# A change to a kernel

A Trainium2 kernel in raw Bass. Each change is traced through the code before it is run; then its result is given, and at the end why.

## The inputs

From the reference program:

~~~python
kernel_name = 'mk_cond_seq_d1_seqx_r2_fe01f2'
~~~

The reference program's inputs, by name, type and shape:

~~~text
x: float32 [2, 2048, 512]
cond_1024: float32 [2, 512]
mask_BxSxSx11_ik0: int32 [2, 2048, 2048, 11]
L0_cond_W_self: float32 [512, 1024]
L0_cond_b_self: float32 [512]
L0_cond_w_bias: float32 [11]
L0_cond_b_bias: float32 []
L0_cond_Wq: float32 [2, 512, 512]
L0_cond_bq: float32 [2, 512]
L0_cond_Wk: float32 [2, 512, 512]
L0_cond_bk: float32 [2, 512]
L0_cond_Wout: float32 [2, 16, 32, 512]
L0_cond_bout: float32 [2, 512]
~~~

## The kernel

This version passes the check below. Parts that the changes do not touch are left out, as marked.

~~~python
from contextlib import ExitStack
import concourse.bass as bass
from concourse import mybir
F32 = mybir.dt.float32
F32R = mybir.dt.float32r
I32 = mybir.dt.int32
ALU = mybir.AluOpType
ACT = mybir.ActivationFunctionType
AX_X = mybir.AxisListType.X
P = 128
B = 2
F = 512
H = 16
DH = F // H
NG = 20
ND = 2
L = 11
DM = ND * NG
HM = H * DM
HALF = HM // 2
KC = F // P
TPG = 4
HPG = 3
NB = (H + HPG - 1) // HPG
BK = HPG * DM
BF = HPG * DH
Z_ROW = BK
VB_Z = 2 * DM
VB_K = VB_Z + 4
NEG = -9000000000000000.0
HUGE = 3.0e38
SCALE = float(DH) ** -0.5
C_BSELF = 0
C_BQ = C_BSELF + KC
C_BK = C_BQ + ND * KC
C_Q = C_BK + ND * KC
C_WB = C_Q + KC * B
C_BB = C_WB + L
NCOLS = C_BB + 1
def build(nc, x, xT, x20, adj, wselfT, w1, wqT, wkT, woT, cols, bout, out):
    G = x.shape[0]
    GPB = G // B
    N20 = B * NG
    with ExitStack() as ctx:
        def sb(name, shape, dt=F32):
            return ctx.enter_context(nc.sbuf_tensor(name, shape, dt))
        def sem(name):
            return ctx.enter_context(nc.semaphore(name))
        def sems(name, n):
# ... lines 50 to 61 stand in the diff
        ident = sb("ident", [P, P])
# ... lines 63 to 90 stand in the diff
        expd = m_flat[:, HM:2 * HM]
        wT = m_flat[:, 2 * HM:2 * HM + NB * P]
        outb = m_flat[:, 2 * HM + NB * P:2 * HM + NB * P + 2 * F].rearrange("p (s n) -> p s n", s=2)
        xT_sb = sb("xT_sb", [P, TPG, KC, P])
        xh = sb("xh", [P, TPG, KC, P], F32R)
        xl = sb("xl", [P, TPG, KC, P], F32R)
        x_sb = sb("x_sb", [P, TPG, F])
        rowsum = sb("rowsum", [P, TPG])
        rs_junk = sb("rs_junk", [P, F])
        adj_sb = sb("adj_sb", [P, TPG, L, DM], I32)
        vb = sb("vb", [P, TPG, DM])
        cond = sb("cond", [P, TPG, DM])
        negvb = sb("negvb", [P, TPG, DM])
        cap = sb("cap", [P, TPG, DM])
        vbn = sb("vbn", [P, TPG, P])
        vbT = sb("vbT", [P, 2, P], F32R)
        mx = sb("mx", [P, H * ND])
        den = sb("den", [P, H * ND])
        rden = sb("rden", [P, H * ND])
        w = sb("w", [P, NB, P])
        def ps(name, shape):
            return ctx.enter_context(nc.psum_tensor(name, shape, F32))
        lgP = ps("lgP", [P, 2, 512])
# ... lines 114 to 133 stand in the diff
        vbtr_done = sem("vbtr_done")
        xT_in, x_in = sems("xT_in", TPG), sems("x_in", TPG)
        adj_in, adj_used = sem("adj_in"), sem("adj_used")
        xh_ready, xl_ready, rowsum_ready, z_ready = sem("xh_ready"), sem("xl_ready"), sem("rowsum_ready"), sem("z_ready")
        vb_step, vb_ready, cap_ready = sem("vb_step"), sem("vb_ready"), sem("cap_ready")
        lg_done, self_done = sem("lg_done"), sems("self_done", TPG)
        masked, max_ready, shifted, exp_ready = sem("masked"), sem("max_ready"), sem("shifted"), sem("exp_ready")
        den_ready, rden_ready, w_ready = sem("den_ready"), sem("rden_ready"), sem("w_ready")
        tr_done, tr_copied = sem("tr_done"), sem("tr_copied")
        pv_done, fin_ready, stored = sem("pv_done"), sem("fin_ready"), sems("stored", 2)
        W_STEPS = 3
        TR_COPIES = 2
        VB_STEPS = L + 3
        LABELS = (0, 2, 7, 9, L)
        def raw(n):
            t = xT_sb[:, :, :, :].rearrange("p a b c -> p (a b c)") if n % 4 < 2 else \
                x_sb[:, :, :].rearrange("p a b -> p (a b)")
            return t[:, (n % 2) * 2 * F:(n % 2 + 1) * 2 * F].rearrange("p (c n) -> p c n", c=2)
# ... lines 152 to 187 stand in the diff
                sp.dma_start(x_sb[:, k, :], x[0, k]).then_inc(x_in[k], 16)
            sp.wait_ge(vblk_zeroed, 1)
            sp.wait_ge(crow_ready, 2)
# ... lines 191 to 213 stand in the diff
                for k in range(TPG):
                    if more:
                        sp.wait_ge(xl_ready, TPG * i + k + 1)
                        sp.dma_start(xT_sb[:, k, :, :], xT[i + 1, k]).then_inc(xT_in[k], 16)
                    sp.wait_ge(fin_ready, TPG * i + k + 1)
                    sp.dma_start(out[i, k], outb[:, k % 2, :]).then_inc(stored[k % 2], 16)
                    if more:
                        sp.dma_start(x_sb[:, k, :], x[i + 1, k]).then_inc(x_in[k], 16)
                    if more_adj and k == TPG - 2:
                        sp.wait_ge(adj_used, i + 2)
                        sp.dma_start(adj_sb[:, :, :, :], adj[i + 2]).then_inc(adj_in, 16)
            turn(0, True, True)
            with sp.Fori(1, G - 2) as i:
# ... lines 227 to 229 left out
            for s in range(2):
                sp.wait_ge(stored[s], 16 * G * TPG // 2)
        @block.tensor
        def _(pe):
            def mm(o, a, b, start, stop):
                return nc.tensor.matmul(o, a, b, start=start, stop=stop, skip_group_check=True)
            pe.wait_ge(x20_in, 16)
            pe.wait_ge(consts_ready, 3)
            for c in range(KC):
                last = nc.tensor.transpose(auxP[0][:, c * N20:(c + 1) * N20], x20_sb[:, c * P:(c + 1) * P],
                                           ident[0:N20, 0:N20])
            last.then_inc(x20T_done, 1)
            pe.wait_ge(vcqx_ready, 2)
            for c in range(KC):
                last = mm(auxP[1][:, 0:N20], ones[:, :], vcq[:, c, 0:N20], c == 0, c == KC - 1)
            last.then_inc(sum20_done, 1)
            def passes(o, pairs):
                for n, (a_hi, a_lo, b_hi, b_lo) in enumerate(pairs):
                    mm(o, a_hi, b_hi, n == 0, False)
# ... lines 249 to 339 stand in the diff
                pe.wait_ge(xl_ready, t + 1)
                free(pe, masked, t)
                s = k % TPG
                for c in range(KC):
                    for a, g in ((xh, g_hi), (xh, g_lo), (xl, g_hi)):
                        for h in range(2):
                            mm(lgP[:, h, 0:HALF], a[:, s, c, :], g[:, b, c, h * HALF:(h + 1) * HALF],
                               c == 0 and a is xh and g is g_hi, False)
                if not first:
                    free(pe, vbT_ready, t - 1)
                for h in range(2):
                    last = mm(lgP[:, h, 0:HALF], vbT[0:VB_K, k % 2, :], rep[0:VB_K, b, h * HALF:(h + 1) * HALF],
                              False, True)
                last.then_inc(lg_done, 1)
            def self_rows(i, k, first=False):
                t = TPG * i + k
                if not first:
                    free(pe, fin_ready, t - 1)
                s = k % TPG
                for c in range(KC):
                    for a, g in ((xh, ws_hi), (xh, ws_lo), (xl, ws_hi)):
                        last = mm(outP[k % 2][:, :], a[:, s, c, :], g[:, c, :],
                                  c == 0 and a is xh and g is ws_hi, False)
                last.then_inc(self_done[s], 1)
            def turned(i, k):
# ... lines 365 to 367 left out
                for e in range(NB):
                    last = nc.tensor.transpose(trP[:, e // 4, (e % 4) * P:(e % 4 + 1) * P], w[:, e, :], ident[:, :])
                last.then_inc(tr_done, 1)
            def turned_vb(i, k):
# ... lines 372 to 374 left out
                pe.wait_ge(vb_ready, i2 + 1)
                pe.wait_ge(z_ready, t + 1)
                nc.tensor.transpose(auxP[0][:, 0:P], vbn[:, s2, :], ident[:, :]).then_inc(vbtr_done, 1)
            def values(i, k, b):
                t = TPG * i + k
                pe.wait_ge(tr_copied, TR_COPIES * t + TR_COPIES)
                for e in range(NB):
                    n = min(BF, F - e * BF)
# ... lines 383 to 395 stand in the diff
                for k in range(TPG):
                    more = not (last and k == TPG - 1)
                    if more:
                        i1, _ = slot_of(i, k + 1)
# ... lines 400 to 412 left out
        def _(act):
            def split_hi(i, k):
# ... lines 415 to 417 left out
                nc.scalar.activation(xh[:, s, :, :], xT_sb[:, s, :, :], ACT.Copy).then_inc(xh_ready, 1)
                act.wait_ge(x_in[s], 16 * i2 + 16)
                free(act, rowsum_ready, TPG * i + k)
                nc.scalar.activation(rs_junk[:, :], x_sb[:, s, :], ACT.Copy,
                                     accum_out=rowsum[:, s:s + 1]).then_inc(rowsum_ready, 1)
            def upper(first, end):
                for n in range(first, end):
                    act.wait_ge(raw_in[n % 4], 16 * (n // 4) + 16)
                    nc.scalar.activation(pieces[n][1], raw(n), ACT.Copy).then_inc(part_hi, 1)
            def copy_m(n):
                act.wait_ge(m_done, n + 1)
                nc.scalar.activation(m_sb[:, n, :], foldP[n % 4], ACT.Copy).then_inc(m_ready, 1)
# ... lines 430 to 479 stand in the diff
                free(act, w_ready, W_STEPS * t)
                nc.scalar.activation(expd, logit, ACT.Exp).then_inc(exp_ready, 1)
            exponentials(0, 0)
            def turn(i, last):
                for k in range(TPG):
# ... lines 485 to 487 left out
                    nc.scalar.activation(wT[:, 0:4 * P], trP[:, 0, :], ACT.Copy).then_inc(tr_copied, 1)
                    nc.scalar.activation(wT[:, 4 * P:NB * P], trP[:, 1, 0:2 * P], ACT.Copy).then_inc(tr_copied, 1)
                    if not (last and k >= TPG - 2):
                        act.wait_ge(vbtr_done, t + 1)
                        act.wait_ge(lg_done, t + 1)
                        nc.scalar.activation(vbT[:, k % 2, :], auxP[0][:, 0:P], ACT.Copy).then_inc(vbT_ready, 1)
# ... lines 494 to 502 left out
        def _(dve):
            nc.vector.memset(vcq[:, 0:KC, N20:N20 + B], 0.0).then_inc(vcqx_ready, 1)
            nc.vector.memset(keyblk[:, :, :, :, :], 0.0).then_inc(keyblk_zeroed, 1)
            dve.wait_ge(x20T_done, 1)
            nc.vector.tensor_copy(vcq[:, 0:KC, 0:N20], auxP[0][:, 0:KC * N20].rearrange("p (c n) -> p c n", c=KC))\
                .then_inc(vcqx_ready, 1)
            dve.wait_ge(sum20_done, 1)
            nc.vector.tensor_scalar(z20[:, :], auxP[1][:, 0:N20], 0.0, None, ALU.not_equal).then_inc(z20_ready, 1)
            dve.wait_ge(cols_in, 16)
            q_cols = cols_sb[:, C_Q:C_Q + KC * B].rearrange("p (c b) -> p c b", b=B)
            dve.wait_ge(z20_ready, 1)
            nc.vector.tensor_tensor(
                vcq[:, KC:2 * KC, 0:N20].rearrange("p c (b m) -> p c b m", b=B),
# ... lines 516 to 545 stand in the diff
                ins.then_inc(vb_step, 1)
                dve.wait_ge(vb_step, VB_STEPS * i + step)
            def edge_bias(i, first, end):
                if first == 0:
                    dve.wait_ge(adj_in, 16 * i + 16)
                    link(nc.vector.tensor_scalar(vb[:, :, :], adj_l[0], w_bias[0], cols_sb[:, C_BB:C_BB + 1],
                                                 ALU.mult, ALU.add), i, 1)
                for j in range(max(first, 1), end):
                    link(nc.vector.scalar_tensor_tensor(vb[:, :, :], adj_l[j], w_bias[j], vb[:, :, :],
                                                        ALU.mult, ALU.add), i, j + 1)
            def edge_rows(i):
                link(nc.vector.tensor_copy(vbn[:, :, 0:DM].bitcast(F32R), vb[:, :, :]), i, L + 1)
                nc.vector.tensor_tensor(vbn[:, :, DM:2 * DM].bitcast(F32R), vb[:, :, :], vbn[:, :, 0:DM],
                                        ALU.subtract).then_inc(vb_ready, 1)
            def edge_cap(i):
                ins = nc.vector.tensor_reduce(cond[:, :, :], adj_sb[:, :, :, :].rearrange("p t l m -> p t m l"),
                                              AX_X, ALU.add)
                link(ins, i, L + 2)
                nc.vector.tensor_scalar(negvb[:, :, :], vb[:, :, :], NEG, None, ALU.add).then_inc(adj_used, 1)
            def edge_cap_in(i):
                link(nc.vector.tensor_scalar(cond[:, :, :], cond[:, :, :], 0.0, HUGE, ALU.is_gt, ALU.mult), i, L + 3)
                dve.wait_ge(adj_used, i + 1)
                nc.vector.tensor_tensor(cap[:, :, :], negvb[:, :, :], cond[:, :, :], ALU.add).then_inc(cap_ready, 1)
            def row_flags(i, k):
                i2, s = slot_of(i, k)
                dve.wait_ge(rowsum_ready, TPG * i + k + 1)
                nc.vector.tensor_scalar(vbn[:, s, VB_Z:VB_Z + 2], rowsum[:, s:s + 1].to_broadcast([P, 2]),
                                        0.0, None, ALU.not_equal).then_inc(z_ready, 1)
            def shift(i, k):
# ... lines 575 to 577 left out
                nc.vector.tensor_tensor(
                    logit.rearrange("p (a h n) -> p a h n", a=2, n=DM),
                    lgP[:, :, 0:HALF].rearrange("p a (h n) -> p a h n", n=DM),
                    cap[:, k, :].unsqueeze(1).unsqueeze(1).to_broadcast([P, 2, H // 2, DM]),
                    ALU.min).then_inc(masked, 1)
                dve.wait_ge(masked, t + 1)
                soft = logit.rearrange("p (g m) -> p g m", m=NG)
                nc.vector.tensor_reduce(mx[:, :], soft, AX_X, ALU.max).then_inc(max_ready, 1)
                dve.wait_ge(max_ready, t + 1)
                nc.vector.tensor_tensor(soft, soft, mx[:, :].unsqueeze(2).to_broadcast([P, H * ND, NG]),
                                        ALU.subtract).then_inc(shifted, 1)
            def weigh(i, k):
                t = TPG * i + k
                dve.wait_ge(exp_ready, t + 1)
                nc.vector.tensor_reduce(den[:, :], expd.rearrange("p (g m) -> p g m", m=NG), AX_X, ALU.add)\
# ... lines 593 to 598 left out
                nf = full // NG
                nc.vector.tensor_tensor(
                    w[:, 0:NB - 1, 0:BK].rearrange("p e (g m) -> p e g m", m=NG),
                    expd[:, 0:full].rearrange("p (e g m) -> p e g m", e=NB - 1, m=NG),
                    rden[:, 0:nf].rearrange("p (e g) -> p e g", e=NB - 1).unsqueeze(3)
                    .to_broadcast([P, NB - 1, BK // NG, NG]), ALU.mult).then_inc(w_ready, 1)
                nc.vector.tensor_tensor(
                    w[:, NB - 1, 0:HM - full].rearrange("p (g m) -> p g m", m=NG),
                    expd[:, full:HM].rearrange("p (g m) -> p g m", m=NG),
                    rden[:, nf:].unsqueeze(2).to_broadcast([P, H * ND - nf, NG]), ALU.mult).then_inc(w_ready, 1)
                nc.vector.tensor_scalar(w[:, :, Z_ROW:Z_ROW + 1], rowsum[:, k:k + 1].unsqueeze(1)
                                        .to_broadcast([P, NB, 1]), 0.0, None, ALU.not_equal).then_inc(w_ready, 1)
            def finish(i, k):
                t = TPG * i + k
                dve.wait_ge(pv_done, t + 1)
                dve.wait_ge(x_in[k], 16 * i + 16)
                free(dve, stored[k % 2], 16 * (2 * i + k // 2))
                nc.vector.scalar_tensor_tensor(outb[:, k % 2, :], outP[k % 2][:, :], 0.0, x_sb[:, k, :],
                                               ALU.max, ALU.add).then_inc(fin_ready, 1)
# ... lines 618 to 627 stand in the diff
                r = slice(h * DH, (h + 1) * DH)
# ... lines 629 to 635 stand in the diff
            dve.wait_ge(crow_ready, 1)
            nc.vector.tensor_tensor(crow[:, :], crow[:, :], bout_sb[:, 1, :], ALU.add).then_inc(crow_ready, 1)
            dve.wait_ge(qc_done, 1)
            qcP = trP[:, 0, 0:ND * KC * 4].rearrange("p (c n) -> p c n", n=4)
            nc.vector.tensor_copy(qc[:, :, 0:B], qcP[:, :, 0:B]).then_inc(qc_ready, 1)
            nc.vector.tensor_tensor(qc[:, :, B:B + 1], qcP[:, :, B:B + 1],
# ... lines 642 to 661 stand in the diff
            row_flags(0, 2)
            def turn(i, last):
                for k in range(TPG):
                    more = not (last and k == TPG - 1)
# ... lines 666 to 668 left out
                    if not last and k < 2:
                        edge_bias(i + 1, LABELS[2 * k], LABELS[2 * k + 1])
# ... lines 671 to 675 left out
                    if not last and k < 2:
                        edge_bias(i + 1, LABELS[2 * k + 1], LABELS[2 * k + 2])
                    if not last and k == 1:
                        dve.wait_ge(vbtr_done, TPG * i + 2)
                        edge_rows(i + 1)
                    if not last and k == 2:
                        edge_cap(i + 1)
                        edge_cap_in(i + 1)
# ... lines 684 to 688 left out
        def _(pool):
            nc.gpsimd.memset(ident[:, :], 0.0).then_inc(consts_ready, 1)
            nc.gpsimd.memset(ones[:, :], 1.0).then_inc(consts_ready, 1)
            pool.wait_ge(consts_ready, 1)
            nc.gpsimd.affine_select(out=ident[:, :], in_=ident[:, :], compare_op=ALU.not_equal, fill=1.0, base=0,
                                    pattern=[[-1, P]], channel_multiplier=1).then_inc(consts_ready, 1)
            nc.gpsimd.memset(bout_sb[:, :, :], 0.0).then_inc(bout_zeroed, 1)
            nc.gpsimd.memset(vbn[:, :, VB_Z:VB_K], 1.0).then_inc(vbn_set, 1)
            nc.gpsimd.memset(vbn[:, :, VB_K:P], 0.0).then_inc(vbn_set, 1)
            nc.gpsimd.memset(rep_f, 0.0).then_inc(rep_step, 1)
            for part in range(2):
                pool.wait_ge(rep_step, part + 1)
                nc.gpsimd.affine_select(out=rep_f, in_=rep_f, compare_op=ALU.not_equal, fill=1.0,
                                        base=-part * DM, pattern=[[0, H], [-1, DM]], channel_multiplier=1)\
                    .then_inc(rep_step, 1)
            pool.wait_ge(rep_step, 3)
            for b in range(B):
                nc.gpsimd.tensor_copy(rep[:, b, :], rep_f).then_inc(rep_ready, 1)
# ... lines 707 to 710 left out
            def split_lo(i, k):
                i2, s = slot_of(i, k)
                pool.wait_ge(xh_ready, TPG * i + k + 1)
                free(pool, self_done[s], i2)
                nc.gpsimd.tensor_tensor(xl[:, s, :, :], xT_sb[:, s, :, :], xh[:, s, :, :].bitcast(F32),
                                        ALU.subtract).then_inc(xl_ready, 1)
# ... lines 717 to 728 left out
def kernel(**inputs):
# ... lines 730 to 735 left out
    adj = arr("mask_BxSxSx11_ik0")
# ... lines 737 to 766 left out
~~~

## The check

Each version is built for the chip and then run in the instruction-level simulator with its race detector on. The run must end, and the outputs must be finite and agree with the reference within bounds. A version can fail by a data race, a semaphore race, a deadlock, NaN or inf, wrong values, a read of memory that it has not written, or a refusal by the build. The simulator fills memory that was never written with NaN and refuses most reads of bytes that still belong to an earlier tile. The race detector takes semaphore waits and drains, with what follows from them, as order. Queue order serves between TensorE's matmuls and transposes, except in the row-tile case below; on another engine it does not order a compute instruction's write after an earlier compute instruction's read, whatever the distance. It also counts as data races, when nothing orders them, two engines on one PSUM bank and 32-partition quadrant, reads included; two matmuls from different row tiles of one tiling mode into one bank and quadrant; and two Pool instructions in which different Q7 cores both read or both write the same 16 partitions, the cores being counted from each operand's start partition. A wait on an engine's compute instruction covers its earlier compute instructions. Most reads of SBUF or PSUM bytes last written under another tensor's name are refused, padding included.

## Change 1, to the kernel above

~~~diff
--- before.py
+++ after.py
@@ -50,12 +50,12 @@
             return [sem(f"{name}{j}") for j in range(n)]
         ws_hi = sb("ws_hi", [P, KC, F], F32R)
         ws_lo = sb("ws_lo", [P, KC, F], F32R)
-        w2_hi = sb("w2_hi", [P, KC, F], F32R)
-        w2_lo = sb("w2_lo", [P, KC, F], F32R)
         w1_hi = sb("w1_hi", [P, KC, F], F32R)
         w1_lo = sb("w1_lo", [P, KC, F], F32R)
-        wq_hi = sb("wq_hi", [P, KC, F], F32R)
-        wq_lo = sb("wq_lo", [P, KC, F], F32R)
+        wq0_hi = sb("wq0_hi", [P, KC, F], F32R)
+        wq0_lo = sb("wq0_lo", [P, KC, F], F32R)
+        w2_sb = sb("w2_sb", [P, KC, F])
+        wo0_sb = sb("wo0_sb", [P, KC, F])
         g_hi = sb("g_hi", [P, B, KC, HM], F32R)
         g_lo = sb("g_lo", [P, B, KC, HM], F32R)
         cols_sb = sb("cols_sb", [P, NCOLS])
@@ -63,28 +63,29 @@
         ones = sb("ones", [P, P])
         x20_sb = sb("x20_sb", [N20, F])
         vcq = sb("vcq", [P, 2 * KC, N20 + B])
-        vcq_hi = sb("vcq_hi", [P, 2 * KC, N20 + B], F32R)
-        vcq_lo = sb("vcq_lo", [P, 2 * KC, N20 + B], F32R)
-        rows_a = sb("rows_a", [N20 + B, ND, F])
+        vT = sb("vT", [P, ND, KC, N20])
+        v_rows = sb("v_rows", [N20, ND, F])
         rows_q = sb("rows_q", [B + 1, ND, F])
         crow = sb("crow", [B + 1, F])
         z20 = sb("z20", [P, N20])
         s20T = sb("s20T", [P, KC, N20 + B + 1])
-        s20T_hi = sb("s20T_hi", [P, KC, N20 + B + 1], F32R)
-        s20T_lo = sb("s20T_lo", [P, KC, N20 + B + 1], F32R)
+        cT_hi = sb("cT_hi", [P, KC, B + 1], F32R)
+        cT_lo = sb("cT_lo", [P, KC, B + 1], F32R)
         keyblk = sb("keyblk", [P, ND * KC, B, 4, NG])
         qc = sb("qc", [P, ND * KC, B + 1])
         rep = sb("rep", [P, B, HM], F32R)
         vblk = sb("vblk", [P, B, F])
         bout_sb = sb("bout_sb", [B + 1, ND, F])
         m_sb = sb("m_sb", [P, ND * KC, F])
-        def as_wk(t):
+        def two_weights(t):
             return t[:, :, :, :].rearrange("p a b c -> p (a b c)")[:, 0:ND * KC * F]\
                 .rearrange("p (d c n) -> p d c n", d=ND, c=KC)
         gc_hi, gc_lo = (t[0:B + 1, :, :].rearrange("p a b -> p (a b)")[:, 0:B * HM]
-                        .rearrange("p (b n) -> p b n", b=B) for t in (wq_hi, wq_lo))
-        wk_hi, wk_lo = as_wk(g_hi), as_wk(g_lo)
-        wo_hi, wo_lo = (w2_hi, w1_hi), (w2_lo, w1_lo)
+                        .rearrange("p (b n) -> p b n", b=B) for t in (wq0_hi, wq0_lo))
+        wk_sb = two_weights(g_hi)
+        wq1 = two_weights(g_lo)
+        wq_hi, wq_lo = (wq0_hi[:, :, :], wq1[:, 0]), (wq0_lo[:, :, :], wq1[:, 1])
+        wo_sb = (wo0_sb, w2_sb)
         m_flat = m_sb[:, :, :].rearrange("p a b -> p (a b)")
         rep_f = m_flat[:, (ND * KC - 2) * F:(ND * KC - 2) * F + HM]
         logit = m_flat[:, 0:HM]
@@ -114,20 +115,20 @@
         outP = [ps("outP0", [P, 512]), ps("outP1", [P, 512])]
         trP = ps("trP", [P, 2, 512])
         auxP = [ps("auxP0", [P, 512]), ps("auxP1", [P, 512])]
-        foldP = [lgP[:, 0, :], lgP[:, 1, :], outP[0][:, :], outP[1][:, :]]
+        foldP = [outP[0][:, :], lgP[:, 0, :], lgP[:, 1, :], outP[1][:, :]]
         x20_in, cols_in, bout_in = sem("x20_in"), sem("cols_in"), sem("bout_in")
         raw_in, part_hi, part_lo = sems("raw_in", 4), sem("part_hi"), sem("part_lo")
+        w2_in, wk_in, wo_in = sem("w2_in"), sem("wk_in"), sem("wo_in")
         consts_ready, keyblk_zeroed, bout_zeroed = sem("consts_ready"), sem("keyblk_zeroed"), sem("bout_zeroed")
         vbn_set, w_set, vblk_zeroed = sem("vbn_set"), sem("w_set"), sem("vblk_zeroed")
         x20T_done, vcqx_ready, sum20_done, z20_ready, vcq_ready = (
             sem("x20T_done"), sem("vcqx_ready"), sem("sum20_done"), sem("z20_ready"), sem("vcq_ready"))
-        s20_done, s20_ready = sem("s20_done"), sem("s20_ready")
-        rows_ready, s20T_done, s20T_set, qrow_done, qrow_ready, krow_done, krow_ready = (
-            sem("rows_ready"), sem("s20T_done"), sem("s20T_set"), sem("qrow_done"), sem("qrow_ready"),
-            sem("krow_done"), sem("krow_ready"))
+        s20T_done, s20T_ready, cT_ready = sem("s20T_done"), sem("s20T_ready"), sem("cT_ready")
+        qrow_done, qrow_ready = sem("qrow_done"), sem("qrow_ready")
         m_done, m_ready = sem("m_done"), sem("m_ready")
         k_done, key_ready, qc_done, qc_ready = sem("k_done"), sem("key_ready"), sem("qc_done"), sem("qc_ready")
         fold_done, fold_hi, fold_lo = sem("fold_done"), sem("fold_hi"), sem("fold_lo")
+        vT_done, vT_ready = sem("vT_done"), sem("vT_ready")
         v_done, v_ready, crow_done, crow_ready = sem("v_done"), sem("v_ready"), sem("crow_done"), sem("crow_ready")
         vblk_in, rep_in, rep_ready, rep_step = sem("vblk_in"), sem("rep_in"), sem("rep_ready"), sem("rep_step")
         vb01_done, vb01_ready, vbT_ready = sem("vb01_done"), sem("vb01_ready"), sem("vbT_ready")
@@ -152,36 +153,41 @@
         def halves(dram, hi, lo):
             return [(dram[a * P:(a + 2) * P, :].rearrange("(c p) n -> p c n", p=P), hi[:, a:a + 2, :], lo[:, a:a + 2, :])
                     for a in range(0, KC, 2)]
-        pieces = halves(wselfT[0:F], ws_hi, ws_lo) + halves(wselfT[F:2 * F], w2_hi, w2_lo)
+        w1_pieces, wq0_pieces = halves(w1, w1_hi, w1_lo), halves(wqT[0], wq_hi[0], wq_lo[0])
+        pieces = [w1_pieces[0], wq0_pieces[0], w1_pieces[1], wq0_pieces[1]]
+        M0_PARTS = len(pieces)
+        pieces += halves(wselfT[0:F], ws_hi, ws_lo)
         WS_PARTS = len(pieces)
-        pieces += halves(w1, w1_hi, w1_lo) + halves(wqT[0], wq_hi, wq_lo)
-        WQ0_PARTS = len(pieces)
-        pieces += halves(wkT[0], wk_hi[:, 0], wk_lo[:, 0]) + halves(wkT[1], wk_hi[:, 1], wk_lo[:, 1])
-        WK_PARTS = len(pieces)
-        pieces += halves(woT[0], wo_hi[0], wo_lo[0])
-        WO0_PARTS = len(pieces)
-        pieces += halves(wqT[1], wq_hi, wq_lo)
-        WQ1_PARTS = len(pieces)
-        pieces += halves(woT[1], wo_hi[1], wo_lo[1])
+        pieces += halves(wqT[1], wq_hi[1], wq_lo[1])
+        def whole(dram):
+            return dram.rearrange("(c p) n -> p c n", p=P)
         def slot_of(i, k):
             return i + k // TPG, k % TPG
         def free(eng, s, n):
             if not (isinstance(n, int) and n <= 0):
                 eng.wait_ge(s, n)
+        folds = [(ic, c) for ic in (KC, *range(KC)) for c in range(KC)]
+        MIDDLE = 7
+        vb01P = trP[:, 0, 256:256 + 2 * P]
         block = ctx.enter_context(nc.Block())
         @block.sync
         def _(sp):
             sp.dma_start(x20_sb[:, :], x20).then_inc(x20_in, 16)
             sp.dma_start(cols_sb[:, :], cols).then_inc(cols_in, 16)
             for n, (src, _, _) in enumerate(pieces):
+                if n == M0_PARTS:
+                    sp.dma_start(w2_sb[:, :, :], whole(wselfT[F:2 * F])).then_inc(w2_in, 16)
                 if n >= 4:
                     sp.wait_ge(part_lo, n - 3)
                 sp.dma_start(raw(n), src).then_inc(raw_in[n % 4], 16)
-                if n == WQ0_PARTS:
-                    sp.dma_start(adj_sb[:, :, :, :], adj[0]).then_inc(adj_in, 16)
-                if n == WK_PARTS:
-                    sp.wait_ge(bout_zeroed, 1)
-                    sp.dma_start(bout_sb[B:B + 1, :, :], bout).then_inc(bout_in, 16)
+            for d in range(ND):
+                sp.dma_start(wk_sb[:, d], whole(wkT[d]).bitcast(F32R)).then_inc(wk_in, 16)
+            sp.dma_start(adj_sb[:, :, :, :], adj[0]).then_inc(adj_in, 16)
+            sp.dma_start(wo_sb[0][:, :, :], whole(woT[0])).then_inc(wo_in, 16)
+            sp.wait_ge(bout_zeroed, 1)
+            sp.dma_start(bout_sb[B:B + 1, :, :], bout).then_inc(bout_in, 16)
+            sp.wait_ge(s20T_done, 1)
+            sp.dma_start(wo_sb[1][:, :, :], whole(woT[1])).then_inc(wo_in, 16)
             sp.wait_ge(part_lo, len(pieces))
             for k in range(TPG):
                 sp.dma_start(xT_sb[:, k, :, :], xT[0, k]).then_inc(xT_in[k], 16)
@@ -191,23 +197,21 @@
             for b in range(B):
                 sp.dma_start(vblk[Z_ROW:Z_ROW + 1, b, :], crow[b:b + 1, :]).then_inc(vblk_in, 16)
                 sp.dma_start(vblk[Z_ROW + 1:Z_ROW + 2, b, :], crow[B:B + 1, :]).then_inc(vblk_in, 16)
-            def value_rows(d):
+            sp.wait_ge(fold_hi, KC)
+            sp.wait_ge(fold_lo, KC)
+            sp.wait_ge(rep_ready, 2)
+            for r, part in enumerate((gc_hi, gc_lo)):
+                for b in range(B):
+                    sp.dma_start(rep[VB_Z + r:VB_Z + r + 1, b, :].bitcast(F32), part[b:b + 1, b, :].bitcast(F32)).then_inc(rep_in, 16)
+                sp.dma_start(rep[VB_Z + 2 + r:VB_Z + 3 + r, :, :].bitcast(F32), part[B:B + 1, :, :].bitcast(F32)).then_inc(rep_in, 16)
+            for d in range(ND):
                 sp.wait_ge(v_ready, d + 1)
                 for b in range(B):
                     for j in range(HPG):
                         r = slice(j * DM + d * NG, j * DM + (d + 1) * NG)
                         sp.dma_start(vblk[r, b, :].rearrange("p (h n) -> p h n", n=DH)[:, j::HPG, :],
-                                     rows_a[b * NG:(b + 1) * NG, d, :].rearrange("p (h n) -> p h n", n=DH)[:, j::HPG, :])\
+                                     v_rows[b * NG:(b + 1) * NG, d, :].rearrange("p (h n) -> p h n", n=DH)[:, j::HPG, :])\
                             .then_inc(vblk_in, 16)
-            value_rows(0)
-            sp.wait_ge(fold_hi, KC * (KC + 1))
-            sp.wait_ge(fold_lo, KC * (KC + 1))
-            sp.wait_ge(rep_ready, 2)
-            for r, part in enumerate((gc_hi, gc_lo)):
-                for b in range(B):
-                    sp.dma_start(rep[VB_Z + r:VB_Z + r + 1, b, :].bitcast(F32), part[b:b + 1, b, :].bitcast(F32)).then_inc(rep_in, 16)
-                sp.dma_start(rep[VB_Z + 2 + r:VB_Z + 3 + r, :, :].bitcast(F32), part[B:B + 1, :, :].bitcast(F32)).then_inc(rep_in, 16)
-            value_rows(1)
             sp.wait_ge(adj_used, 1)
             sp.dma_start(adj_sb[:, :, :, :], adj[1]).then_inc(adj_in, 16)
             def turn(i, more, more_adj):
@@ -249,91 +253,91 @@
                     mm(o, a_hi, b_lo, False, False)
                     last = mm(o, a_lo, b_hi, False, n == len(pairs) - 1)
                 return last
-            pe.wait_ge(vcq_ready, 4)
-            pe.wait_ge(part_lo, WS_PARTS)
-            passes(trP[0:N20 + B, 0, :], [(vcq_hi[:, c, :], vcq_lo[:, c, :], h[:, c % KC, :], lo[:, c % KC, :])
-                                          for c in range(2 * KC)
-                                          for h, lo in (((ws_hi, ws_lo), (w2_hi, w2_lo))[c // KC],)])\
-                .then_inc(s20_done, 1)
-            def fold_w(d, c):
+            def turned_product(o, pairs):
+                for n in range(KC):
+                    for j, (a, b) in enumerate(pairs):
+                        last = mm(o[:, n, :], a[:, n * P:(n + 1) * P], b, j == 0, j == len(pairs) - 1)
+                return last
+            def fold_w(d, c, first, end):
                 n = d * KC + c
-                if n >= 4:
-                    pe.wait_ge(m_ready, n - 3)
                 cs = slice(c * P, (c + 1) * P)
-                passes(foldP[n % 4], [(wq_hi[:, f, cs], wq_lo[:, f, cs], w1_hi[:, f, :], w1_lo[:, f, :])
-                                      for f in range(KC)]).then_inc(m_done, 1)
+                for f in range(first, end):
+                    mm(foldP[n % 4], wq_hi[d][:, f, cs], w1_hi[:, f, :], f == 0, False)
+                    mm(foldP[n % 4], wq_hi[d][:, f, cs], w1_lo[:, f, :], False, False)
+                    last = mm(foldP[n % 4], wq_lo[d][:, f, cs], w1_hi[:, f, :], False, f == KC - 1)
+                if end == KC:
+                    last.then_inc(m_done, 1)
             def q_rows(d):
                 if d:
                     pe.wait_ge(qrow_ready, d)
-                cc = slice(N20, N20 + B + 1)
-                passes(auxP[1][0:B + 1, :], [(s20T_hi[:, f, cc], s20T_lo[:, f, cc], wq_hi[:, f, :], wq_lo[:, f, :])
+                passes(auxP[1][0:B + 1, :], [(cT_hi[:, f, :], cT_lo[:, f, :], wq_hi[d][:, f, :], wq_lo[d][:, f, :])
                                              for f in range(KC)]).then_inc(qrow_done, 1)
-            def v_rows(d):
-                passes(trP[0:N20, 1 - d, :], [(s20T_hi[:, f, 0:N20], s20T_lo[:, f, 0:N20],
-                                               wo_hi[d][:, f, :], wo_lo[d][:, f, :]) for f in range(KC)])\
-                    .then_inc(v_done, 1)
-            pe.wait_ge(part_lo, WQ0_PARTS)
-            fold_w(0, 0)
-            pe.wait_ge(rows_ready, 1)
-            for f in range(KC):
-                last = nc.tensor.transpose(auxP[0][:, f * 64:f * 64 + N20 + B],
-                                           rows_a[0:N20 + B, 0, f * P:(f + 1) * P], ident[0:N20 + B, 0:N20 + B])
-            last.then_inc(s20T_done, 1)
+            for half in range(2):
+                pe.wait_ge(part_lo, 2 * half + 2)
+                for c in range(KC):
+                    fold_w(0, c, half * KC // 2, (half + 1) * KC // 2)
+            pe.wait_ge(vcq_ready, 2)
+            pe.wait_ge(raw_in[0], 32)
+            pe.wait_ge(raw_in[1], 32)
+            pe.wait_ge(w2_in, 16)
+            turned_product(auxP[0][:, 0:KC * 64].rearrange("p (n m) -> p n m", n=KC)[:, :, 0:N20 + B],
+                           [((raw(f // 2)[:, f % 2] if f < KC else w2_sb[:, f - KC, :]), vcq[:, f, :])
+                            for f in range(2 * KC)]).then_inc(s20T_done, 1)
+            pe.wait_ge(part_lo, len(pieces))
+            pe.wait_ge(m_ready, 1)
+            fold_w(1, 0, 0, KC)
+            pe.wait_ge(cT_ready, 2)
+            q_rows(0)
             for c in range(1, KC):
-                fold_w(0, c)
-            pe.wait_ge(s20_ready, 3)
-            pe.wait_ge(s20T_set, 2)
-            q_rows(0)
-            pe.wait_ge(part_lo, WK_PARTS)
+                pe.wait_ge(m_ready, c + 1)
+                fold_w(1, c, 0, KC)
+            pe.wait_ge(s20T_ready, 3)
+            pe.wait_ge(wk_in, 16 * ND)
             for d in range(ND):
-                passes(trP[0:N20, d, :], [(s20T_hi[:, f, 0:N20], s20T_lo[:, f, 0:N20],
-                                           wk_hi[:, d, f, :], wk_lo[:, d, f, :]) for f in range(KC)])\
-                    .then_inc(krow_done, 1)
-            pe.wait_ge(part_lo, WQ1_PARTS)
-            fold_w(1, 0)
-            pe.wait_ge(krow_ready, ND)
-            for n in range(ND * KC):
-                last = nc.tensor.transpose(auxP[0][:, n * N20:(n + 1) * N20],
-                                           rows_a[0:N20, n // KC, n % KC * P:(n % KC + 1) * P], ident[0:N20, 0:N20])
+                last = turned_product(trP[:, 0, d * KC * N20:(d + 1) * KC * N20].rearrange("p (n m) -> p n m", n=KC),
+                                      [(wk_sb[:, d, f, :].bitcast(F32), s20T[:, f, 0:N20]) for f in range(KC)])
             last.then_inc(k_done, 1)
-            for c in range(1, KC):
-                fold_w(1, c)
             q_rows(1)
-            pe.wait_ge(key_ready, 4)
+            pe.wait_ge(wo_in, 16 * ND)
+            for d in range(ND):
+                last = turned_product(trP[:, 1, d * KC * N20:(d + 1) * KC * N20].rearrange("p (n m) -> p n m", n=KC),
+                                      [(wo_sb[d][:, f, :], s20T[:, f, 0:N20]) for f in range(KC)])
+            last.then_inc(vT_done, 1)
             for f in range(KC):
                 last = nc.tensor.transpose(auxP[0][0:B + 1, f * P:(f + 1) * P], s20T[:, f, N20:N20 + B + 1], ident[:, :])
             last.then_inc(crow_done, 1)
-            v_rows(0)
+            pe.wait_ge(key_ready, 4)
             pe.wait_ge(qrow_ready, ND)
             for n in range(ND * KC):
                 last = nc.tensor.transpose(trP[:, 0, n * 4:n * 4 + B + 1],
                                            rows_q[:, n // KC, n % KC * P:(n % KC + 1) * P], ident[0:B + 1, 0:B + 1])
             last.then_inc(qc_done, 1)
             pe.wait_ge(m_ready, ND * KC)
-            pe.wait_ge(key_ready, 4)
             pe.wait_ge(qc_ready, 2)
-            n = 0
-            for c in range(KC):
-                for ic in range(KC + 1):
-                    if n >= 4:
-                        pe.wait_ge(fold_hi, n - 3)
-                        pe.wait_ge(fold_lo, n - 3)
+            for n, (ic, c) in enumerate(folds):
+                if n >= 4:
+                    pe.wait_ge(fold_hi, n - 3)
+                    pe.wait_ge(fold_lo, n - 3)
+                for d in range(ND):
+                    if ic < KC:
+                        o, a = foldP[n % 4], m_sb[:, d * KC + c, ic * P:(ic + 1) * P]
+                    else:
+                        o, a = foldP[n % 4][0:B + 1], qc[:, d * KC + c, :]
+                    o = o[:, 0:B * 4 * DM].rearrange("p (b h n) -> p b h n", b=B, h=4)[:, :, :, d * NG:(d + 1) * NG]
+                    last = mm(o, a, keyblk[:, d * KC + c, :, :, :], d == 0, d == 1)
+                last.then_inc(fold_done, 1)
+                if n == MIDDLE:
+                    pe.wait_ge(vT_ready, 1)
+                    pe.wait_ge(crow_ready, 1)
                     for d in range(ND):
-                        if ic < KC:
-                            o, a = foldP[n % 4], m_sb[:, d * KC + c, ic * P:(ic + 1) * P]
-                        else:
-                            o, a = foldP[n % 4][0:B + 1], qc[:, d * KC + c, :]
-                        o = o[:, 0:B * 4 * DM].rearrange("p (b h n) -> p b h n", b=B, h=4)[:, :, :, d * NG:(d + 1) * NG]
-                        last = mm(o, a, keyblk[:, d * KC + c, :, :, :], d == 0, d == 1)
-                    last.then_inc(fold_done, 1)
-                    n += 1
-            pe.wait_ge(part_lo, len(pieces))
-            v_rows(1)
-            pe.wait_ge(vb_ready, 1)
-            pe.wait_ge(z_ready, 2)
-            for k in range(2):
-                last = nc.tensor.transpose(auxP[1][:, k * P:(k + 1) * P], vbn[:, k, :], ident[:, :])
-            last.then_inc(vb01_done, 1)
+                        for c2 in range(KC):
+                            last = nc.tensor.transpose(auxP[d][0:N20, c2 * P:(c2 + 1) * P], vT[:, d, c2, :], ident[:, :])
+                        last.then_inc(v_done, 1)
+                    pe.wait_ge(vb_ready, 1)
+                    pe.wait_ge(z_ready, 2)
+                    for k in range(2):
+                        last = nc.tensor.transpose(vb01P[:, k * P:(k + 1) * P], vbn[:, k, :], ident[:, :])
+                    last.then_inc(vb01_done, 1)
             def logits(i, k, b, first=False):
                 t = TPG * i + k
                 pe.wait_ge(xh_ready, t + 1)
@@ -383,13 +387,16 @@
                     last = mm(outP[k % 2][:, e * BF:e * BF + n], wT[:, e * P:(e + 1) * P],
                               vblk[:, b, e * BF:e * BF + n], False, e == NB - 1)
                 last.then_inc(pv_done, 1)
-            pe.wait_ge(fold_hi, KC * (KC + 1))
-            pe.wait_ge(fold_lo, KC * (KC + 1))
+            pe.wait_ge(xh_ready, 1)
+            pe.wait_ge(xl_ready, 1)
+            pe.wait_ge(fold_hi, len(folds) - 3)
+            pe.wait_ge(fold_lo, len(folds) - 3)
+            self_rows(0, 0, first=True)
+            pe.wait_ge(fold_hi, len(folds))
+            pe.wait_ge(fold_lo, len(folds))
             pe.wait_ge(rep_in, 16 * 2 * (B + 1))
             pe.wait_ge(vb01_ready, 1)
-            pe.wait_ge(v_ready, ND)
             logits(0, 0, 0, first=True)
-            self_rows(0, 0, first=True)
             pe.wait_ge(vblk_in, 16 * (B * ND * HPG + 2 * B))
             def turn(i, last):
                 b = i // GPB
@@ -430,50 +437,40 @@
             def copy_q(d):
                 act.wait_ge(qrow_done, d + 1)
                 nc.scalar.activation(rows_q[:, d, :], auxP[1][0:B + 1, :], ACT.Copy).then_inc(qrow_ready, 1)
-            upper(0, WQ0_PARTS)
-            act.wait_ge(s20_done, 1)
-            nc.scalar.activation(rows_a[:, 0, :], trP[0:N20 + B, 0, :], ACT.Copy).then_inc(rows_ready, 1)
+            upper(0, WS_PARTS)
             copy_m(0)
-            upper(WQ0_PARTS, WQ0_PARTS + 2)
             copy_m(1)
-            upper(WQ0_PARTS + 2, WK_PARTS)
+            upper(WS_PARTS, len(pieces))
             copy_m(2)
-            upper(WK_PARTS, WO0_PARTS)
             copy_m(3)
+            act.wait_ge(rep_ready, 2)
+            copy_m(4)
             copy_q(0)
-            upper(WO0_PARTS, WQ1_PARTS)
-            act.wait_ge(s20T_done, 1)
-            for d in range(ND):
-                act.wait_ge(krow_done, d + 1)
-                nc.scalar.activation(rows_a[0:N20, d, :], trP[0:N20, d, :], ACT.Copy).then_inc(krow_ready, 1)
-            act.wait_ge(rep_ready, 2)
-            for n in range(KC, ND * KC):
+            for n in range(KC + 1, ND * KC):
                 copy_m(n)
-            upper(WQ1_PARTS, len(pieces))
             copy_q(1)
-            act.wait_ge(k_done, 1)
-            act.wait_ge(v_done, 1)
-            nc.scalar.activation(rows_a[0:N20, 0, :], trP[0:N20, 1, :], ACT.Copy).then_inc(v_ready, 1)
+            act.wait_ge(vT_done, 1)
+            nc.scalar.activation(vT[:, :, :, :], trP[:, 1, 0:ND * KC * N20]
+                                 .rearrange("p (d c m) -> p d c m", d=ND, c=KC), ACT.Copy).then_inc(vT_ready, 1)
             split_hi(0, 0)
             split_hi(0, 1)
             split_hi(0, 2)
-            n = 0
-            for c in range(KC):
-                for ic in range(KC + 1):
-                    act.wait_ge(fold_done, n + 1)
-                    if ic < KC:
-                        o, a = g_hi[:, :, ic, :], foldP[n % 4]
-                    else:
-                        o, a = gc_hi, foldP[n % 4][0:B + 1]
-                    nc.scalar.activation(o[:, :, c * 4 * DM:(c + 1) * 4 * DM].bitcast(F32R),
-                                         a[:, 0:B * 4 * DM].rearrange("p (b n) -> p b n", b=B),
-                                         ACT.Copy, scale=SCALE).then_inc(fold_hi, 1)
-                    n += 1
-            act.wait_ge(v_done, 2)
-            nc.scalar.activation(rows_a[0:N20, 1, :], trP[0:N20, 0, :], ACT.Copy).then_inc(v_ready, 1)
-            act.wait_ge(vb01_done, 1)
-            nc.scalar.activation(vbT[:, :, :], auxP[1][:, 0:2 * P].rearrange("p (s n) -> p s n", s=2), ACT.Copy)\
-                .then_inc(vb01_ready, 1)
+            for n, (ic, c) in enumerate(folds):
+                act.wait_ge(fold_done, n + 1)
+                if ic < KC:
+                    o, a = g_hi[:, :, ic, :], foldP[n % 4]
+                else:
+                    o, a = gc_hi, foldP[n % 4][0:B + 1]
+                nc.scalar.activation(o[:, :, c * 4 * DM:(c + 1) * 4 * DM].bitcast(F32R),
+                                     a[:, 0:B * 4 * DM].rearrange("p (b n) -> p b n", b=B),
+                                     ACT.Copy, scale=SCALE).then_inc(fold_hi, 1)
+                if n == MIDDLE:
+                    for d in range(ND):
+                        act.wait_ge(v_done, d + 1)
+                        nc.scalar.activation(v_rows[:, d, :], auxP[d][0:N20, :], ACT.Copy).then_inc(v_ready, 1)
+                    act.wait_ge(vb01_done, 1)
+                    nc.scalar.activation(vbT[:, :, :], vb01P.rearrange("p (s n) -> p s n", s=2), ACT.Copy)\
+                        .then_inc(vb01_ready, 1)
             def exponentials(i, k):
                 t = TPG * i + k
                 act.wait_ge(shifted, t + 1)
@@ -516,30 +513,24 @@
                 z20[:, :].rearrange("p (b m) -> p b m", b=B).unsqueeze(1).to_broadcast([P, KC, B, NG]),
                 q_cols.unsqueeze(3).to_broadcast([P, KC, B, NG]), ALU.mult).then_inc(vcq_ready, 1)
             nc.vector.tensor_copy(vcq[:, KC:2 * KC, N20:N20 + B], q_cols).then_inc(vcq_ready, 1)
-            dve.wait_ge(vcq_ready, 2)
-            nc.vector.tensor_copy(vcq_hi[:, :, :], vcq[:, :, :]).then_inc(vcq_ready, 1)
-            dve.wait_ge(vcq_ready, 3)
-            nc.vector.tensor_tensor(vcq_lo[:, :, :], vcq[:, :, :], vcq_hi[:, :, :].bitcast(F32), ALU.subtract)\
-                .then_inc(vcq_ready, 1)
             def lower(first, end):
                 for n in range(first, end):
                     dve.wait_ge(part_hi, n + 1)
                     nc.vector.tensor_tensor(pieces[n][2], raw(n), pieces[n][1].bitcast(F32), ALU.subtract)\
                         .then_inc(part_lo, 1)
-            lower(0, WQ0_PARTS)
+            lower(0, len(pieces))
             b_self = cols_sb[:, C_BSELF:C_BSELF + KC]
+            nc.vector.tensor_copy(s20T[:, :, N20 + B:N20 + B + 1], b_self.unsqueeze(2)).then_inc(s20T_ready, 1)
             dve.wait_ge(s20T_done, 1)
             s20P = auxP[0][:, 0:KC * 64].rearrange("p (c n) -> p c n", c=KC)
+            nc.vector.tensor_copy(s20T[:, :, N20:N20 + B], s20P[:, :, N20:N20 + B]).then_inc(s20T_ready, 1)
             nc.vector.tensor_tensor(s20T[:, :, 0:N20], s20P[:, :, 0:N20],
-                                    b_self.unsqueeze(2).to_broadcast([P, KC, N20]), ALU.add).then_inc(s20_ready, 1)
-            nc.vector.tensor_copy(s20T[:, :, N20:N20 + B], s20P[:, :, N20:N20 + B]).then_inc(s20_ready, 1)
-            nc.vector.tensor_copy(s20T[:, :, N20 + B:N20 + B + 1], b_self.unsqueeze(2)).then_inc(s20_ready, 1)
-            dve.wait_ge(s20_ready, 3)
-            nc.vector.tensor_copy(s20T_hi[:, :, :], s20T[:, :, :]).then_inc(s20T_set, 1)
-            dve.wait_ge(s20T_set, 1)
-            nc.vector.tensor_tensor(s20T_lo[:, :, :], s20T[:, :, :], s20T_hi[:, :, :].bitcast(F32), ALU.subtract)\
-                .then_inc(s20T_set, 1)
-            lower(WQ0_PARTS, WQ1_PARTS)
+                                    b_self.unsqueeze(2).to_broadcast([P, KC, N20]), ALU.add).then_inc(s20T_ready, 1)
+            dve.wait_ge(s20T_ready, 3)
+            nc.vector.tensor_copy(cT_hi[:, :, :], s20T[:, :, N20:]).then_inc(cT_ready, 1)
+            dve.wait_ge(cT_ready, 1)
+            nc.vector.tensor_tensor(cT_lo[:, :, :], s20T[:, :, N20:], cT_hi[:, :, :].bitcast(F32), ALU.subtract)\
+                .then_inc(cT_ready, 1)
             adj_l = [adj_sb[:, :, j, :] for j in range(L)]
             w_bias = [cols_sb[:, C_WB + j:C_WB + j + 1] for j in range(L)]
             def link(ins, i, step):
@@ -618,10 +609,8 @@
             edge_bias(0, 0, L)
             dve.wait_ge(vbn_set, 2)
             edge_rows(0)
-            edge_cap(0)
-            edge_cap_in(0)
             b_k = cols_sb[:, C_BK:C_BK + ND * KC]
-            kP = auxP[0][:, 0:ND * KC * N20].rearrange("p (c b m) -> p c b m", b=B, m=NG)
+            kP = trP[:, 0, 0:ND * KC * N20].rearrange("p (c b m) -> p c b m", b=B, m=NG)
             dve.wait_ge(k_done, 1)
             dve.wait_ge(keyblk_zeroed, 1)
             for h in range(4):
@@ -629,7 +618,6 @@
                 nc.vector.tensor_tensor(keyblk[r, :, :, h, :], kP[r],
                                         b_k[r].unsqueeze(2).unsqueeze(2).to_broadcast([DH, ND * KC, B, NG]),
                                         ALU.add).then_inc(key_ready, 1)
-            lower(WQ1_PARTS, len(pieces))
             dve.wait_ge(crow_done, 1)
             dve.wait_ge(bout_in, 16)
             nc.vector.tensor_tensor(crow[:, :], auxP[0][0:B + 1, :], bout_sb[:, 0, :], ALU.add).then_inc(crow_ready, 1)
@@ -642,20 +630,19 @@
                                     cols_sb[:, C_BQ:C_BQ + ND * KC].unsqueeze(2), ALU.add).then_inc(qc_ready, 1)
             row_flags(0, 0)
             row_flags(0, 1)
-            n = 0
-            for c in range(KC):
-                for ic in range(KC + 1):
-                    dve.wait_ge(fold_hi, n + 1)
-                    if ic < KC:
-                        o, hi, a = g_lo[:, :, ic, :], g_hi[:, :, ic, :], foldP[n % 4]
-                    else:
-                        o, hi, a = gc_lo, gc_hi, foldP[n % 4][0:B + 1]
-                    s = slice(c * 4 * DM, (c + 1) * 4 * DM)
-                    nc.vector.scalar_tensor_tensor(o[:, :, s].bitcast(F32R),
-                                                   a[:, 0:B * 4 * DM].rearrange("p (b n) -> p b n", b=B),
-                                                   SCALE, hi[:, :, s].bitcast(F32), ALU.mult, ALU.subtract)\
-                        .then_inc(fold_lo, 1)
-                    n += 1
+            for n, (ic, c) in enumerate(folds):
+                dve.wait_ge(fold_hi, n + 1)
+                if ic < KC:
+                    o, hi, a = g_lo[:, :, ic, :], g_hi[:, :, ic, :], foldP[n % 4]
+                else:
+                    o, hi, a = gc_lo, gc_hi, foldP[n % 4][0:B + 1]
+                cs = slice(c * 4 * DM, (c + 1) * 4 * DM)
+                nc.vector.scalar_tensor_tensor(o[:, :, cs].bitcast(F32R),
+                                               a[:, 0:B * 4 * DM].rearrange("p (b n) -> p b n", b=B),
+                                               SCALE, hi[:, :, cs].bitcast(F32), ALU.mult, ALU.subtract)\
+                    .then_inc(fold_lo, 1)
+            edge_cap(0)
+            edge_cap_in(0)
             shift(0, 0)
             dve.wait_ge(w_set, 2)
             weigh(0, 0)
~~~

### Trace

1. Diff in order.
- Buffers: `w2_hi/lo` are replaced by plain `w2_sb` and `wo0_sb`. `wq_hi/lo` become `wq0_hi/lo`. `vcq_hi/lo`, `rows_a` and `s20T_hi/lo` go; `vT`, `v_rows` and `cT_hi/lo` come.
- Views: `wk_sb` lies over `g_hi` and `wq1` over `g_lo`, both F32R.
- PSUM and semaphores: `foldP` is reordered to outP0, lgP0, lgP1, outP1. `w2_in`, `wk_in`, `wo_in`, `s20T_ready`, `cT_ready`, `vT_done` and `vT_ready` are new.
- SP: piece order changes, whole-weight DMAs go straight into `w2_sb`, `wk_sb` and `wo_sb`, and the `rep` and `vblk` DMAs are reordered.
- PE: direct transposed products, a half-wise `fold_w(0, c)`, a new fold order with a middle block, and an earlier `self_rows(0, 0)`.
- ACT and DVE: copies are reordered to match, fewer splits are made, and `edge_cap(0)` moves after the folds.

2. Space per partition. Removed: 16384 + 2688 + 4096 + 1376 = 24544 bytes. Added: 16384 + 1280 + 4096 + 96 = 21856 bytes. The total shrinks.

3. Aliases. `two_weights` takes ND*KC*F = 4096 of B*KC*HM = 5120 elements, so it fits. `wq1[:, 0]` and `wq1[:, 1]` are [P, 4, 512], which suits `halves(wqT[1], wq_hi[1], wq_lo[1])`.

4. Pieces: 0 to 3 are w1 and wq0 interleaved, 4 and 5 are ws, 6 and 7 are wq1. `part_lo` >= 2 gives the first halves of w1 and wq0; >= 4 gives the second. `fold_w(0, c, 0, 2)` and then `(2, 4)` keep four groups open, each in its own bank, so no start flag clears another's bits.

5. Does PE read the right raw bytes? `raw(0)` and `raw(1)` are the same `xT_sb` halves as `raw(4)` and `raw(5)`. `raw_in[0]` >= 32 and `raw_in[1]` >= 32 mean that pieces 4 and 5 have landed. The next overwrite is the `xT_sb` load, and SP has passed `sp.wait_ge(s20T_done, 1)` by then. Closed.

6. The `wo_sb[1]` load overwrites `w2_sb`, whose last reader is the product that raises `s20T_done`. SP waits on it first. The PE operands there are F32 on both sides, `raw`/`w2_sb` with `vcq`.

7. Legality of the new DMAs, one at a time. `w2_sb` and `wo_sb` are F32 tensors filled from weights that are not bitcast, with no F32R on either side. The third is different:
`sp.dma_start(wk_sb[:, d], whole(wkT[d]).bitcast(F32R)).then_inc(wk_in, 16)`.
Its destination is `two_weights(g_hi)`, and `g_hi = sb("g_hi", [P, B, KC, HM], F32R)`. `two_weights` only slices and rearranges, so the destination dtype stays F32R.

8. Does the source's `.bitcast(F32R)` make this a plain copy? The Trainium skill's page "DMA: Bandwidth & Descriptors" says that a float32r source is read as float32, so a float32r destination is always a cast. It also says that a cast during DMA is tied to the GpSimd software path and that this is enforced at build time. This DMA is issued on `sp`, the hardware path. Matching the nominal dtypes therefore does not close the question. The kernel's own `rep` DMAs on `sp` put `.bitcast(F32)` on both sides, the form that avoids the cast; the `wk_sb` line has it on neither side. The instruction is created unconditionally for d = 0 and d = 1, so the refusal meets every build.

9. PSUM after that. `turned_product` for keys fills trP bank 0 columns 0..319 and DVE reads them as `kP`. The later `qc` transposes into that bank wait for `key_ready` 4. The vT product uses trP bank 1 and ACT reads it after `vT_done`. The crow transposes overwrite `s20P` in auxP0 only after `s20T_ready` 3.

10. Middle block, n = 7. auxP0 was read for crow, closed by `crow_ready` 1. auxP1 was read by ACT in `copy_q`, closed by `qrow_ready` 2. `vb01P` is trP bank 0, whose `qc` readers are closed by `qc_ready` 2. The count `z_ready` 2 comes from `row_flags(0, 0)` and `(0, 1)` before DVE's folds. ACT performs the `split_hi` calls that feed them before its folds. No cycle appears.

11. Folds run n = 0..19. `self_rows(0, 0)` writes outP0 after `fold_hi` and `fold_lo` >= 17, and fold 16 is the last user of slot 0. Folds 17, 18 and 19 use lgP0, lgP1 and outP1. `logits` follows the full count of 20.

12. Overwrites of aliases. `g_hi` is first written by ACT after fold n = 4, since folds 0..3 go to `gc`. The wk readers on PE come before every fold, and `fold_done` follows them. `gc_hi` lies over `wq0_hi`, whose last reader is `q_rows(0)`, earlier on PE. `g_lo` holds wq1, last read in `q_rows(1)`, also before the folds.

13. `adj_used` reaches 1 after DVE's folds. SP waits for it only after the `rep` and value DMAs, so DVE does not depend on anything behind that wait for the folds.

14. Weighing: the synchronization traced closes. The float32r destination on the SP queue is certain, and it is met while the kernel is built, before any simulated instruction. The forecast is a build refusal for a casting DMA on a hardware-descriptor queue.

Verdict before the run: the build refuses it (chance of passing: 9 in 100).

### Result

The version was refused by the build.

~~~text
ValueError: only gpsimd can initiate dmas that cast (dtypes that differ, or float32r to float32r), but attempted to cast in_=AP(tensor=DRamTensorHandle(name='in_wkT', shape=VecI64([2, 512, 512]), dtype=dt.float32r, base_partition=0, manual_sbuf_range=None, manual_base_name=None, donated_from=None), offset=0, ap=[[512, 128], [65536, 4], [1, 512]], const_val=None, runtime_checks=(), dep_tracking_offset=None) to out=AP(tensor=SBTensorHandle(name='g_hi', shape=VecI64([128, 2, 4, 640]), dtype=dt.float32r, base_partition=0, manual_sbuf_range=None, manual_base_name=None, donated_from=None), offset=0, ap=[[5120, 128], [512, 4], [1, 512]], const_val=None, runtime_checks=(), dep_tracking_offset=None)
  line 751, in kernel: build(nc, *(aps[k] for k in arrays), out)
  line 173, in build: @block.sync
  line 184, in _: sp.dma_start(wk_sb[:, d], whole(wkT[d]).bitcast(F32R)).then_inc(wk_in, 16)
~~~

## Trying a fix

Step 8 found this fault. The message's `in_wkT` and `g_hi`, both `dt.float32r`, are the two sides of the `wk_sb` DMA on `sp`, at its line 184; line 173 is the enclosing block. A repair needs plain float32 on both sides.

~~~diff
--- before.py
+++ after.py
@@ -182,5 +182,5 @@
                 sp.dma_start(raw(n), src).then_inc(raw_in[n % 4], 16)
             for d in range(ND):
-                sp.dma_start(wk_sb[:, d], whole(wkT[d]).bitcast(F32R)).then_inc(wk_in, 16)
+                sp.dma_start(wk_sb[:, d].bitcast(F32), whole(wkT[d])).then_inc(wk_in, 16)
             sp.dma_start(adj_sb[:, :, :, :], adj[0]).then_inc(adj_in, 16)
             sp.dma_start(wo_sb[0][:, :, :], whole(woT[0])).then_inc(wo_in, 16)
~~~

The old kernel loaded `wkT` into float32 `raw` slots on `sp`, so the unbitcast source is float32; both sides now match and no cast remains. The key product already reads `wk_sb` as float32, and the same bytes land in the same place. The `rep` DMAs use this form on an F32R buffer. Counts and space are unchanged. The remaining risk is a race or wrong value in the reordered setup that the refusal hid; steps 9 to 13 found none. Chance of passing: 87 in 100.

The patched version was refused by the build.

~~~text
DOES NOT COMPILE: [INTERNAL_ERROR] [NCC_INLA001] Unhandled exception with message: === BIR verification failed ===
Reason: Instruction output is consumed by FP32r matmult I-615 but is not rounded to FP32r
Instruction: I-67
Opcode: DMACopy
Instruction Source: (DMACopy: I-67)Source Kernel "kernel:"File "kernel.py",line 184
Output index: 0
Argument AP:
Access Pattern: [[5120,128],[512,4],[1,512]]
Offset: 0
Memory Location: {g_hi}@SB<0,82048>(128x20480)#Internal DebugInfo: <g_hi||[128, 2, 4, 640]>
[cut]
~~~

### A second try, on top of the first

The first try cured the cast, but its patch fell short: `wk_sb` still lay in `g_hi`. The new refusal names line 184's DMACopy I-67, offset 0 in `g_hi`, with [512,4],[1,512]: the load of `wkT[0]`. Its unrounded float32 output counts as consumed by FP32r matmult I-615. Which line that is the message does not say, and its trace is cut; likely it is a `logits` product, since `logits` reads `g_hi` as F32R. The folds' ACT writes come between, but the verifier evidently does not count them as replacing the load. The change and the first try set it off together, by loading `wkT` by DMA straight into `two_weights(g_hi)` as float32. A repair that keeps this unrounded load needs storage that only float32 matmuls read. The printed buffers add up to about 209408 bytes per partition, so a new 16384-byte buffer is too much. `wo0_sb` and `w2_sb` are float32 and can hold `wkT` first, `woT` after `k_done`.

~~~diff
--- before.py
+++ after.py
@@ -83,5 +83,5 @@
         gc_hi, gc_lo = (t[0:B + 1, :, :].rearrange("p a b -> p (a b)")[:, 0:B * HM]
                         .rearrange("p (b n) -> p b n", b=B) for t in (wq0_hi, wq0_lo))
-        wk_sb = two_weights(g_hi)
+        wk_sb = (wo0_sb, w2_sb)
         wq1 = two_weights(g_lo)
         wq_hi, wq_lo = (wq0_hi[:, :, :], wq1[:, 0]), (wq0_lo[:, :, :], wq1[:, 1])
@@ -181,12 +181,13 @@
                     sp.wait_ge(part_lo, n - 3)
                 sp.dma_start(raw(n), src).then_inc(raw_in[n % 4], 16)
-            for d in range(ND):
-                sp.dma_start(wk_sb[:, d].bitcast(F32), whole(wkT[d])).then_inc(wk_in, 16)
+            sp.dma_start(wk_sb[0][:, :, :], whole(wkT[0])).then_inc(wk_in, 16)
             sp.dma_start(adj_sb[:, :, :, :], adj[0]).then_inc(adj_in, 16)
-            sp.dma_start(wo_sb[0][:, :, :], whole(woT[0])).then_inc(wo_in, 16)
             sp.wait_ge(bout_zeroed, 1)
             sp.dma_start(bout_sb[B:B + 1, :, :], bout).then_inc(bout_in, 16)
             sp.wait_ge(s20T_done, 1)
-            sp.dma_start(wo_sb[1][:, :, :], whole(woT[1])).then_inc(wo_in, 16)
+            sp.dma_start(wk_sb[1][:, :, :], whole(wkT[1])).then_inc(wk_in, 16)
+            sp.wait_ge(k_done, 1)
+            for d in range(ND):
+                sp.dma_start(wo_sb[d][:, :, :], whole(woT[d])).then_inc(wo_in, 16)
             sp.wait_ge(part_lo, len(pieces))
             for k in range(TPG):
@@ -296,5 +297,5 @@
             for d in range(ND):
                 last = turned_product(trP[:, 0, d * KC * N20:(d + 1) * KC * N20].rearrange("p (n m) -> p n m", n=KC),
-                                      [(wk_sb[:, d, f, :].bitcast(F32), s20T[:, f, 0:N20]) for f in range(KC)])
+                                      [(wk_sb[d][:, f, :], s20T[:, f, 0:N20]) for f in range(KC)])
             last.then_inc(k_done, 1)
             q_rows(1)
~~~

Both weights now pass through float32 buffers that only float32 matmuls read, so neither refusal remains. `wkT[1]` overwrites `w2_sb` after `s20T_done`; both `woT` loads wait for `k_done`, which follows the last key reads. Counts stay at 32, and space is unchanged. The new SP wait needs only loads issued before it, so no cycle appears. A further build rule or a race in the reordered setup, never yet simulated, remains the risk. Chance of passing: 84 in 100.

The patched version passed the check.

The pass shows both refusals gone; the patched version was not run on a chip. The patch cures the fault for the check. It gives up `wkT` in `g_hi`, and the loads of `wkT[1]` and `woT` start later; that new order is needed once the buffers are shared. The first cause's "A repair needs plain float32 on both sides" holds only for a load that is not started on gpsimd, since gpsimd may start a DMA that casts; that way was not tried. Even on `sp` it is incomplete: for a load from a kernel input that rounds nothing, the storage must also feed no FP32r matmul. No run tested the second patch's hunks alone.

## Why change 1 failed

The first refusal follows the rule that only gpsimd can start a DMA that casts, float32r to float32r included. It comes from the build's message and agrees with the Trainium skill's page "DMA: Bandwidth & Descriptors". The first trip, d = 0, already meets it.

The second rule comes from the back end's verifier: a load from a kernel input into a tensor that an FP32r matmult consumes must be rounded to FP32r by the instruction that writes it. A plain float32 load from DRAM rounds nothing. Here it was held against FP32r matmult I-615, most likely a `logits` product, although the code writes rounded values over the alias before those products.

Before the change `wkT` came in through `raw(n)`, views of the F32 tensors `xT_sb` and `x_sb`. ACT and DVE, not a DMA, then wrote the F32R pieces, which kept both rules.

On a chip. The build refuses this version, so no program exists and nothing reaches a chip.

The trace in hindsight. The forecast was right. Steps 7 and 8 decided it, and both hold. Recounted: 24544 bytes removed and 21856 added, 4096 of 5120 elements used by the alias, 20 folds with fold 16 last in slot 0. The trace named no second fault; the first try brought one in, since its `.bitcast(F32)` load writes `g_hi` unrounded: step 12 follows the order of reads and writes on the aliases and does not ask whether what lands in `g_hi` is rounded. The refused version itself was never simulated. The patched version was, and passed, which bears out the synchronization of steps 4 to 6 and 9 to 13 where the patches leave it alone; the loads into `w2_sb` and `wo0_sb` have a new order. Steps 7 and 8 rested on no left-out lines; step 10's "No cycle appears" also depends on waits inside `split_hi`, part of which (lines 415 to 417) is left out.

To carry over. When a change loads weights by DMA straight into a view of a float32r tensor, follow the dtype through slices and bitcasts on both sides: float32r to float32r is a cast, which only gpsimd may start. Seeing both sides as F32 removes the cast but rounds nothing, so an unrounded load from a kernel input also needs storage that no FP32r matmul reads.
